# A change to a kernel

A Trainium2 kernel in raw Bass. Each change is traced through the code before it is run; then its result is given, and at the end why.

## The kernel

This version passes the check below. Parts that the changes do not touch are left out, as marked.

~~~python
from contextlib import ExitStack
import concourse.bass as bass
from concourse import mybir
F32 = mybir.dt.float32
I32 = mybir.dt.int32
BF16 = mybir.dt.bfloat16
U32 = mybir.dt.uint32
F32R = mybir.dt.float32r
ALU = mybir.AluOpType
ACT = mybir.ActivationFunctionType
AX = mybir.AxisListType
P = 128
BIG = 1.0e30
EPS = 1e-5
SLOPE = 0.2
def build(nc, x, src, dst, gW, att_src, att_dst, g_bias, gW_res, ln1_g, ln1_b, ln2_g, ln2_b,
          f_w1, f_b1, f_w2, f_b2, Wr, br, ln_g, ln_b, W1, b1, W2, b2, out):
    N, D = x.shape
    HEADS, HD = att_src.shape
# ... lines 20 to 23 left out
    NT = -(-N // P)
    NB = -(-NT // 4)
    EB = 256
    NEB = dst.shape[0] // EB
    WIN = NT + 1
    GS = 8
    NG = -(-(NEB + NT - 1) // GS)
    NSTEP = NG * GS
    NK = -(-NSTEP // P)
    GT = 2 * GS
# ... lines 34 to 44 left out
    with ctx:
        pe, dve, act, pool, sp = nc.tensor, nc.vector, nc.scalar, nc.gpsimd, nc.sync
        def sem(name):
            return ctx.enter_context(nc.semaphore(name))
# ... lines 49 to 55 left out
            return tensor[:, offset:offset + size].rearrange(
                f"p ({' '.join(names)}) -> p {' '.join(names)}", **{n: d for n, d in zip(names, shape)})
        def tiles_of(b):
            return min(4, NT - 4 * b)
        def rows_of(b):
            return slice(4 * b * P, (4 * b + tiles_of(b)) * P)
        node_table = dram("node_table", [NT * P, ROW])
        residual = dram("residual", [NT * P, D])
        turned = dram("turned", [NT, P, D])
        step_new = dram("step_new", [NK * P, EB])
        step_last = dram("step_last", [NK * P, EB])
        expert_rows = dram("expert_rows", [E * CAP + SLOT, XROW])
        step_win = dram("step_win", [NK * P, 1], I32)
        WSZ = KC * HID
        PIECE = 512
        NPIECE = 2 * WSZ // PIECE
        split_w = dram("split_w", [E + 1, 2, 2, P, WSZ])
        bank = [ctx.enter_context(nc.psum_tensor(f"bank{i}", [P, 512], F32)) for i in range(8)]
        def keep(name, shape, dt=F32):
            return ctx.enter_context(nc.sbuf_tensor(name, shape, dt))
        ident = keep("ident", [P, P])
        iota_row = keep("iota_row", [P, P])
        iota16 = keep("iota16", [P, P], BF16)
        ident16 = keep("ident16", [P, P], BF16)
        ones = keep("ones", [P, P])
        neg_half = keep("neg_half", [P, 8])
        norm_bufs = [[keep(f"{name}{i}", shape) for name, shape in (("stats", [P, 4, 6]), ("mv", [P, 4, 2]), ("rstd", [P, 4]))]
                     for i in range(2)]
        filled = keep("filled", [P, E])
        wr_sb = keep("wr_sb", [P, KC, E])
        br_b = keep("br_b", [P, E])
        g2 = keep("g2", [P, 2, KC])
        fb1 = keep("fb1", [P, MC])
        epar = keep("epar", [P, E, 2 * KC + MC])
        pos = keep("pos", [P, 2, 4, 2], I32)
        slot_number = keep("slot_number", [1, NS], I32)
        fill_id = keep("fill_id", [P, 2], I32)
        win_mem = keep("win_mem", [P, WIN * WROW])
        win = cut(win_mem, 0, WIN, WROW)
        early = ExitStack()
        def sb1(name, shape, dt=F32):
# ... lines 97 to 111 stand in the diff
        xnT = [part(o + i * KC * 512, KC, 512) for i in range(2)]
        o += 2 * KC * 512
        Wc = part(o, KC, D + 2 * HEADS)
        o += KC * (D + 2 * HEADS)
        att = part(o, 2, D)
        att_tmp = part(o + 2 * D, D)
        assert o + 3 * D <= OH0 and KC * P == D
        src_col = sb1("src_col", [P, NK * P, 2], I32)
        dst_col = sb1("dst_col", [P, NK * P, 2])
        last_col = sb1("last_col", [P, NK * P, 2])
        win_row = sb1("win_row", [1, NSTEP], I32)
        win_delta = sb1("win_delta", [1, NG, GS], I32)
        win_word = sb1("win_word", [1, NG], I32)
        g1 = sb1("g1", [P, 2, KC])
        node_sum = [[sb1(f"node_{name}{i}", shape) for name, shape in (("stats", [P, 4, 6]), ("mv", [P, 4, 2]), ("root", [P, 4]))]
                    for i in range(2)]
        Wres = sb1("Wres", [P, KC, D])
        bias_row = sb1("bias_row", [1, D])
        xn_in, res_out = [[sb1(f"{n}{i}", [P, D]) for i in range(2)] for n in ("xn_in", "res_out")]
        PB0 = OH0
        first = part(PB0, NEB).bitcast(I32)
        first_w = part(PB0 + 400, NEB)
        iota_b = part(PB0 + 800, 400).bitcast(I32)
        le = part(PB0 + 1200, NEB)
        rows_i = part(PB0 + 1600, NK, EB).bitcast(I32)
        rows_s = part(PB0 + 1600 + NK * EB, NK, EB)
        rows_d = part(PB0 + 1600 + 2 * NK * EB, NK, EB + 2)
        rows_n = part(PB0 + 1600 + 3 * NK * EB + 16, NK, EB)
        assert PB0 + 1600 + 4 * NK * EB + 16 <= OT0 + 2 * GT * P
        src_f = rows_i[:, :, :].bitcast(F32)
        count = sb1("count", [P, 4 * 5])
        kf, tf, wf = count[:, 0:NK], count[:, NK:2 * NK], count[:, 2 * NK:3 * NK]
        kcol = sb1("kcol", [P, NK], I32)
        tk_i = sb1("tk_i", [P, NK], I32)
        wk_i = sb1("wk_i", [P, NK], I32)
        iota_i = part(OT0 + 2 * GT * P - P, P).bitcast(I32)
        seg_new = [sb1(f"seg_new{i}", [HEADS * GS, EB]) for i in range(2)]
# ... lines 149 to 161 stand in the diff
        score, scale_arg = exponent[:, 0:GT, :], exponent[:, GT:GT + GS, :]
        piece_full = [sb1(f"piece_full{i}", [P, PIECE]) for i in range(2)]
        piece_hi, piece_lo = ([sb1(f"piece_{n}{i}", [P, PIECE], F32R) for i in range(2)] for n in ("hi", "lo"))
        early.close()
        SBUF_END = 229344
        table_at = [SBUF_END]
        def sb4(name, shape, dt=F32):
            size = 4
            for d in shape[1:]:
                size *= d
            table_at[0] -= -(-size // 32) * 32
            return nc.alloc_sbuf_tensor_at(name, shape, dt, offset=table_at[0])
        per_exp = sb4("per_exp", [P, 4, E])
        slot_e = sb4("slot_e", [1, NS, E])
        slot_f = sb4("slot_f", [1, 5, NS])
        slot_i = sb4("slot_i", [1, 3, NS], I32)
        fill_at = sb4("fill_at", [1, E], I32)
        filling = sb4("filling", [P, 2, XROW])
        middle = ExitStack()
        def sb2(name, shape, dt=F32):
            return middle.enter_context(nc.sbuf_tensor(name, shape, dt))
        BUF = GT * ROW
        layer_w2 = sb2("layer_w2", [P, BUF], F32R)
        layer_in = sb2("layer_in", [P, BUF])
        layer_hid = sb2("layer_hid", [P, BUF], F32R)
        layer_w1 = sb2("layer_w1", [P, BUF], F32R)
        assert NG >= NGB and KC * HID * 2 <= BUF and 17 * D <= BUF and MC * 512 <= BUF
        fw1_hi, fw1_lo = [cut(layer_w1, i * KC * HID, KC, HID) for i in range(2)]
        fw2_hi, fw2_lo = [cut(layer_w2, i * MC * D, MC, D) for i in range(2)]
        res_in, x_in = [[cut(layer_in, (8 * s_ + 4 * i) * D, 4, D) for i in range(2)] for s_ in range(2)]
        g2_row = cut(layer_in, 16 * D, D)
        hid_hi = cut(layer_hid, 0, MC, 512)
        layer_rounded = sb2("layer_rounded", [P, MC * 512 + 4 * KC * 512], F32R)
        hid_lo = cut(layer_rounded, 0, MC, 512)
        o = MC * 512
        out_hi, out_lo = [[cut(layer_rounded, o + (2 * s_ + i) * KC * 512, KC, 512) for s_ in range(2)] for i in range(2)]
        o += 4 * KC * 512
        layer_mem = sb2("layer_mem", [P, 16 * D + 4 * D + 2 * KC * 512 + 4 * 512 + 2 * D])
        rows = [cut(layer_mem, 4 * i * D, 4, D) for i in range(4)]
        zrow = cut(layer_mem, 16 * D, 4, D)
        o = 20 * D
# ... lines 203 to 221 left out
        def sb3(name, shape, dt=F32):
            return late.enter_context(nc.sbuf_tensor(name, shape, dt))
        NTB = 6
        eround = sb3("expert_rounded", [P, 8 * WSZ + 4 * MC * SLOT + 4 * KC * SLOT], F32R)
        w1_hi, w1_lo = [[cut(eround, (2 * s_ + i) * WSZ, KC, HID) for i in range(2)] for s_ in range(2)]
        w2_hi, w2_lo = [[cut(eround, (4 + 2 * s_ + i) * WSZ, MC, D) for i in range(2)] for s_ in range(2)]
        o = 8 * WSZ
        ehid_hi, ehid_lo = [[cut(eround, o + (2 * s_ + i) * MC * SLOT, MC, SLOT) for i in range(2)] for s_ in range(2)]
        o += 4 * MC * SLOT
        xin_hi, xin_lo = [[cut(eround, o + (2 * s_ + i) * KC * SLOT, KC, SLOT) for i in range(2)] for s_ in range(2)]
        b2_b = cut(win_mem, 0, E, D)
        expert_mem = sb3("expert_mem", [P, 6 * XROW + 6 * D + 4 * SLOT + KC * SLOT])
        xin = [cut(expert_mem, i * 2 * XROW, 2, XROW) for i in range(3)]
        o = 6 * XROW
        yout = [cut(expert_mem, o + i * 2 * D, 2, D) for i in range(3)]
        o += 6 * D
        ehid_full = [cut(expert_mem, o + i * 2 * SLOT, 2, SLOT) for i in range(2)]
        o += 4 * SLOT
        xin_full = cut(expert_mem, o, KC, SLOT)
        slot_tok, slot_gate = sb3("slot_tok", [P, NTB, 2], I32), sb3("slot_gate", [P, NTB, 2])
        par = [sb3(f"par{i}", [P, 2 * KC + MC]) for i in range(3)]
        late.close()
        const_loaded, small_loaded = sem("const_loaded"), sem("small_loaded")
        pool_const, dve_const, dve_step, act_step, pool_step = (
            sem(n) for n in ("pool_const", "dve_const", "dve_step", "act_step", "pool_step"))
        x_loaded = [sem(f"x_loaded{i}") for i in range(3)]
        win_set = sem("win_set")
        tail_cleared = sem("tail_cleared")
        stats_ready, root_ready, normed = sem("stats_ready"), sem("root_ready"), sem("normed")
        x_turned, xnT_ready = sem("x_turned"), sem("xnT_ready")
        h_made, h_kept, table_written = sem("h_made"), sem("h_kept"), sem("table_written")
        turned_stored = [sem(f"turned_stored{i}") for i in range(2)]
        res_consts, res_made, res_kept = sem("res_consts"), sem("res_made"), sem("res_kept")
        xn_loaded, residual_written = [[sem(f"{n}{i}") for i in range(2)] for n in ("xn_loaded", "residual_written")]
        prep_loaded, steps_located, win_stored = sem("prep_loaded"), sem("steps_located"), sem("win_stored")
        firsts_ready, firsts_spread, counted_steps = sem("firsts_ready"), sem("firsts_spread"), sem("counted_steps")
        rows_gathered, new_ready, last_ready = sem("rows_gathered"), sem("new_ready"), sem("last_ready")
        steps_stored = sem("steps_stored")
        cols_turned, cols_copied, src_as_float = sem("cols_turned"), sem("cols_copied"), sem("src_as_float")
        gathered = [sem(f"gathered{i}") for i in range(NGB)]
        seg_loaded = [sem(f"seg_loaded{i}") for i in range(2)]
# ... lines 263 to 275 stand in the diff
        def nodes_sp():
            load_x(0)
            for k in range(KC):
                sp.dma_start(Wc[:, k, 0:D], gW[k * P:(k + 1) * P, :]).then_inc(const_loaded, 16)
            for s, vec in enumerate((att_src, att_dst)):
                sp.dma_start(att[:, s, :], vec.rearrange("h d -> (h d)").unsqueeze(0).to_broadcast([P, D])).then_inc(const_loaded, 16)
            prep_sp(0)
            with nc.allow_non_contiguous_dma(reason="a few small vectors, one element per partition"):
                sp.dma_start(g1[:, 0, :], ln1_g.rearrange("(k p) -> p k", p=P)).then_inc(const_loaded, 16)
                sp.dma_start(g1[:, 1, :], ln1_b.rearrange("(k p) -> p k", p=P)).then_inc(const_loaded, 16)
            load_x(1)
            for i in range(1, NB + 2):
                if i + 1 < NB:
                    load_x(i + 1)
                if i <= NB:
                    store_turned(i - 1)
                if i >= 2:
                    store_table(i - 2)
                prep_sp(i)
        def store_turned(b):
            n = tiles_of(b)
            sp.wait_ge(xnT_ready, KC * b + KC)
            for k in range(KC):
                sp.dma_start(turned[4 * b:4 * b + n, :, k * P:(k + 1) * P].rearrange("t p c -> p t c"),
                             xnT[b % 2][:, k, 0:n * P].rearrange("p (t c) -> p t c", c=P)).then_inc(turned_stored[b % 2], 16)
        def store_table(b):
            n = tiles_of(b)
            sp.wait_ge(h_kept, 4 * b + n)
            sp.wait_ge(win_set, 2)
            sp.dma_start(node_table[rows_of(b), :].rearrange("(t p) c -> p t c", p=P),
                         win[:, 4 * b:4 * b + n, 0:ROW]).then_inc(table_written, 16)
        def turned_all(eng):
            eng.wait_ge(turned_stored[0], 16 * KC * ((NB + 1) // 2))
            eng.wait_ge(turned_stored[1], 16 * KC * (NB // 2))
        def load_x(b):
            n, buf = tiles_of(b), xs[b % 3]
            if b >= 3:
                sp.wait_ge(x_turned, KC * (b - 3) + KC)
            if b < NB - 1:
                sp.dma_start(buf[:, 0:n, :], x[rows_of(b), :].rearrange("(t p) d -> p t d", p=P)).then_inc(x_loaded[b % 3], 16)
                return
# ... lines 317 to 323 left out
        def step(ins):
            ins.then_inc(dve_step, 1)
            dve_steps[0] += 1
            return dve_steps[0]
# ... lines 328 to 337 left out
        def normalize(j, to, xt, which):
            _, mv, rstd = norm_bufs[which]
            return dve.tensor_scalar(to, xt, mv[:, j, 0:1], rstd[:, j:j + 1], ALU.subtract, ALU.mult)
# ... lines 341 to 367 left out
        def attention_columns():
            dve.wait_ge(const_loaded, 16 * n_const)
            for k in range(KC):
                for s in range(2):
                    t = step(dve.tensor_tensor(att_tmp, Wc[:, k, 0:D], att[:, s, :], ALU.mult))
# ... lines 373 to 381 left out
        def node_stats(b):
# ... lines 383 to 391 left out
            dve.tensor_scalar(mv[:, 0:n, 1], mv[:, 0:n, 1], 1.0 + EPS, EPS * EPS, ALU.mult, ALU.add).then_inc(stats_ready, 1)
        def node_norm(b):
            _, mv, root = node_sum[b % 2]
            dve.wait_ge(root_ready, b + 1)
            for j in range(tiles_of(b)):
                xt = xs[b % 3][:, j, :]
                ins = dve.tensor_scalar(xt, xt, mv[:, j, 0:1], root[:, j:j + 1], ALU.subtract, ALU.mult)
# ... lines 399 to 443 left out
        def nodes_act():
            for i in range(NB + 2):
# ... lines 446 to 456 left out
                if i >= 2:
                    b = i - 2
                    act.wait_ge(win_set, 2)
                    for j in range(tiles_of(b)):
                        w = 4 * b + j
                        act.wait_ge(h_made, w + 1)
                        act.copy(win[:, w, 0:AGG].rearrange("p (h c) -> p h c", c=HC)[:, :, 0:HD],
                                 bank[2 + w % 3][:, 0:D].rearrange("p (h d) -> p h d", d=HD))
                        act.copy(win[:, w, AGG:WROW], bank[2 + w % 3][:, D:D + 2 * HEADS]).then_inc(h_kept, 1)
        dst_rows = dst.rearrange("(b e) -> b e", e=EB)
        src_rows = src.rearrange("(b e) -> b e", e=EB)
# ... lines 468 to 514 left out
        def prep_dve(i):
# ... lines 516 to 539 left out
            if i == 2:
# ... lines 541 to 543 left out
                t = step(dve.tensor_tensor(wf, kf, tf, ALU.subtract))
                dve.wait_ge(dve_step, t)
                dve.tensor_copy(wk_i[:, :], wf).then_inc(steps_located, 1)
                t = step(dve.tensor_scalar(kf, wf, float(P), None, ALU.mult))
                dve.wait_ge(dve_step, t)
            if i == 9:
                wr = win_row[:, :].rearrange("o (g k) -> o g k", k=GS)
                dve.wait_ge(prep_loaded, 32)
                t = step(dve.tensor_tensor(win_delta[:, :, 1:GS], wr[:, :, 1:GS], wr[:, :, 0:1].to_broadcast([1, NG, GS - 1]), ALU.subtract))
# ... lines 553 to 559 left out
            if i == 6:
# ... lines 561 to 563 left out
                for c in range(NK):
                    t = step(dve.tensor_scalar(rows_d[:, c, 1:EB + 1], rows_i[:, c, :], kf[:, c:c + 1], None, ALU.subtract))
                dve.wait_ge(dve_step, t)
                dve.tensor_copy(src_f, rows_s.bitcast(I32)).then_inc(src_as_float, 1)
                for c in range(NK):
                    t = step(dve.tensor_tensor(rows_n[:, c, :], rows_d[:, c, 1:EB + 1], rows_d[:, c, 0:EB], ALU.not_equal))
                dve.wait_ge(dve_step, t)
                dve.tensor_scalar(rows_n, rows_n, -BIG, None, ALU.mult).then_inc(new_ready, 1)
# ... lines 572 to 577 left out
            if i == 9:
                dve.wait_ge(steps_stored, 16)
                for c in range(NK):
                    ins = dve.tensor_tensor(rows_n[:, c, :], rows_d[:, c, 1:EB + 1], rows_d[:, c, 2:EB + 2], ALU.not_equal)
                ins.then_inc(last_ready, 1)
        b_asrc, b_cand, b_edge = bank[0], bank[0], bank[1]
        b_ms = bank[1][:, 16 * GT:16 * GT + 9 * GS]
        b_exp = bank[2][:, 0:(GT + GS) * HEADS].rearrange("p (t h) -> p t h", h=HEADS)
        wgt, scale = b_exp[:, 0:GT, :], b_exp[:, GT:GT + GS, :]
        b_res = bank[3][:, 0:D]
        assert NT <= NG
        n_small = 1 + KC + 3 + 3 * E
        n_table = 16 * NB
        QUART = GT // 4
# ... lines 592 to 599 left out
        def pieces_of(g):
            return range(N_PIECES * g // (NG - 2), N_PIECES * (g + 1) // (NG - 2)) if 0 <= g < NG - 2 else range(0)
# ... lines 602 to 604 left out
        def load_piece(i):
            e, which, q = piece_at(i)
            columns = (HID, D)[which]
            whole, part = (1, columns // PIECE) if columns >= PIECE else (PIECE // columns, 1)
            at, width = q // part * whole, min(columns, PIECE)
            if i >= 2:
                sp.wait_ge(piece_low, i - 1)
            sp.dma_start(piece_full[i % 2][:, :].rearrange("p (k c) -> p k c", k=whole),
                         W_pieces[which][e][:, at:at + whole, q % part * width:(q % part + 1) * width]).then_inc(piece_loaded[i % 2], 16)
# ... lines 614 to 623 left out
        def high_piece(i):
# ... lines 625 to 628 left out
            act.copy(piece_hi[i % 2][:, :], piece_full[i % 2][:, :]).then_inc(piece_high, 1)
# ... lines 630 to 634 left out
        def edges_pool():
            pool.wait_ge(table_written, n_table)
            pool.wait_ge(cols_copied, 2 * NK * 3)
            for g in range(NG):
                if g == 2:
                    turned_all(pool)
                if g >= NGB:
                    pool.wait_ge(summed, GS * (g - NGB) + GS)
                for t in range(GT):
# ... lines 644 to 647 left out
        def edges_sp():
# ... lines 649 to 668 left out
            for g in range(NG):
                for i in pieces_of(g - 1):
                    store_piece(i)
                    if i + 2 < N_PIECES:
                        load_piece(i + 2)
                if g >= 2:
                    sp.wait_ge(masked, g - 1)
                r = slice(g * GS, (g + 1) * GS)
                sp.dma_start(seg_new[g % 2][:, :], step_new[r, :].unsqueeze(1).to_broadcast([GS, HEADS, EB])).then_inc(seg_loaded[g % 2], 16)
                sp.dma_start(seg_last[g % 2][:, :], step_last[r, :].unsqueeze(1).to_broadcast([GS, HEADS, EB])).then_inc(seg_loaded[g % 2], 16)
                next_residual(g - 2)
            next_residual(NG - 2)
            next_residual(NG - 1)
        def load_xn(w):
            if w >= 2:
                sp.wait_ge(res_made, w - 1)
            sp.dma_start(xn_in[w % 2][:, :], turned[w, :, :]).then_inc(xn_loaded[w % 2], 16)
        def store_residual(w):
            sp.wait_ge(res_kept, w + 1)
            sp.dma_start(residual[w * P:(w + 1) * P, :], res_out[w % 2][:, :]).then_inc(residual_written[w % 2], 16)
        def next_residual(w):
            if 0 <= w < NT:
                store_residual(w)
                if w + 2 < NT:
                    load_xn(w + 2)
        def residual_product(w):
            pe.wait_ge(xn_loaded[w % 2], 16 * (w // 2 + 1))
            pe.wait_ge(oht_ready, 2 * min(w + 1, NG - 1) + 1)
            if w == 0:
                pe.wait_ge(res_consts, 16 * (KC + 1))
            for k in range(KC):
                pe.matmul(b_res, xn_in[w % 2][:, k * P:(k + 1) * P], Wres[:, k, :], start=(k == 0), stop=False)
            pe.matmul(b_res, ones[0:1, :], bias_row[0:1, :], start=False, stop=True).then_inc(res_made, 1)
        def keep_residual(w):
            act.wait_ge(res_made, w + 1)
            if w >= 2:
                act.wait_ge(residual_written[w % 2], 16 * (w // 2))
            act.copy(res_out[w % 2][:, :], b_res).then_inc(res_kept, 1)
        def edges_act():
            act.wait_ge(cols_copied, 2 * NK * 3)
            act.wait_ge(new_ready, 1)
            act.wait_ge(steps_stored, 32)
# ... lines 711 to 720 stand in the diff
                    ins.then_inc(act_step, 1)
                    act.wait_ge(act_step, n + 1)
                    act.activation(o16, o16, ACT.Relu, scale=-1.0, bias=ones[:, 0:1]).then_inc(oh_ready, 1)
                    if n >= 2:
                        act.wait_ge(edge_vals, n - 1)
                    for q in range(2):
                        act.wait_ge(oh_turned, 2 * n + q + 1)
                        act.copy(onehot_t[n % 2][:, q * GT // 2:(q + 1) * GT // 2, :],
                                 bank[3 + q][:, :].bitcast(BF16).rearrange("p (t n) -> p t n", n=P)).then_inc(oht_ready, 1)
                    for i in pieces_of(n):
                        high_piece(i)
                    gb = gath[n % NGB].rearrange("p (k j) c -> p k j c", j=2)
                    act.wait_ge(gathered[n % NGB], 16 * GT * (n // NGB + 1))
                    if n >= 1:
                        act.wait_ge(asrc_turned, n)
                    act.copy(asrc[:, :, :, :], gb[:, :, :, AGG:ROW].rearrange("p k j h -> p j k h")).then_inc(asrc_ready, 1)
                if n < NG:
# ... lines 738 to 747 stand in the diff
                    if g >= 1:
# ... lines 749 to 766 stand in the diff
            pe.wait_ge(dve_const, 3)
            for g in range(-1, NG + 1):
                n = g + 1
                if g >= 1:
# ... lines 771 to 777 stand in the diff
                            pe.wait_ge(oht_ready, 2 * (n - 1) + q + 1)
                        if q == 0 and n >= 2:
                            pe.wait_ge(res_kept, min(n - 1, NT))
                        turned = bank[3 + q][:, :].bitcast(BF16)
                        for j in range(GT // 2):
                            ins = pe.transpose(turned[:, j * P:(j + 1) * P], o16[:, q * GT // 2 + j, :], ident16[:, :])
# ... lines 784 to 802 stand in the diff
                    for j in range(2):
                        ins = pe.transpose(b_cand[:, EB + j * 64:EB + (j + 1) * 64], seg_max[:, j * P:(j + 1) * P], ident[0:64, 0:64])
                    ins.then_inc(cand_turned, 1)
# ... lines 806 to 821 stand in the diff
            pe.wait_ge(weighted, NM * g + piece_of(2 * k + 1) + 1)
            pe.wait_ge(oh_wide, g + 1)
            if at >= 3:
                pe.wait_ge(added, at - 2)
            for j in range(2):
                ins = pe.matmul(bank[5 + at % 3][:, 0:AGG], onehot[g % 2][:, 2 * k + j, :], gath[g % NGB][:, 2 * k + j, 0:AGG],
                                start=(j == 0), stop=(j == 1))
            ins.then_inc(summed, 1)
        def edges_dve():
            words = {}
            def window(g, k):
                if g not in words:
                    words[g] = dve.value_load(win_word[0:1, g:g + 1], min_val=0, max_val=(1 << 27) - 1)
                w = words[g] & 63
                if k:
                    w = w + ((words[g] >> (3 + 3 * k)) & 7)
                return nc.s_assert_within(w, 0, WIN - 1, skip_runtime_bounds_check_because="a step's window is at most WIN - 1")
            def node_chain(g):
                ms = b_ms[:, 0:9 * GS].rearrange("p (k c) -> p k c", c=9)
                window(g, 0)
                dve.wait_ge(maxima_made, g + 1)
                t = step(dve.tensor_scalar(absent[:, :], ms[:, :, HEADS], BIG, -BIG, ALU.mult, ALU.add))
                dve.wait_ge(dve_step, t)
                dve.tensor_tensor(newm[:, :, :], ms[:, :, 0:HEADS], absent[:, :].unsqueeze(2).to_broadcast([P, GS, HEADS]), ALU.add).then_inc(maxima_read, 1)
                dve.wait_ge(maxima_read, g + 1)
                for k in range(GS):
                    w = window(g, k)
                    if k:
                        dve.wait_ge(dve_step, t)
                    t = step(dve.tensor_copy(old[:, k, :], win[:, w, AGG:WROW]))
                    yield
                    dve.wait_ge(dve_step, t)
                    t = step(dve.tensor_tensor(win[:, w, AGG:ROW], win[:, w, AGG:ROW], newm[:, k, :], ALU.max))
                    yield
                dve.wait_ge(dve_step, t)
                if g >= 1:
                    dve.wait_ge(edge_vals, g)
                step(dve.tensor_tensor(newm[:, :, :], newm[:, :, :], old[:, :, 0:HEADS], ALU.max))
                t = step(dve.tensor_copy(nodeval[:, :, 0:HEADS], old[:, :, HEADS:2 * HEADS]))
                yield
                dve.wait_ge(dve_step, t)
                for m in (newm[:, :, :], old[:, :, 0:HEADS]):
# ... lines 864 to 893 stand in the diff
            for g in range(-1, NG + 1):
                n = g + 1
                if g >= 0:
                    small = node_chain(g) if g < NG else iter(())
                    next(small, None)
                    for k in range(GS if g >= 1 else 0):
                        p, at = g - 1, (g - 1) * GS + k
                        if k < QUART:
                            messages(p, 3 + k)
                            next(small, None)
                        w = window(p, k)
                        acc = win[:, w, 0:AGG]
                        acc_h = acc.rearrange("p (h c) -> p h c", c=HC)
                        dve.wait_ge(weights_ready, p + 1)
                        if at:
                            dve.wait_ge(added, at)
                        t_scaled = step(dve.tensor_tensor(acc_h, acc_h, scale[:, k, :].unsqueeze(2).to_broadcast([P, HEADS, HC]), ALU.mult))
                        next(small, None)
                        dve.wait_ge(dve_step, t_scaled)
                        dve.wait_ge(summed, at + 1)
                        dve.tensor_tensor(acc, acc, bank[5 + at % 3][:, 0:AGG], ALU.add).then_inc(added, 1)
                        next(small, None)
                    for _ in small:
                        pass
                if n < NG:
                    for i in pieces_of(n):
                        low_piece(i)
                    dve.wait_ge(asrc_turned, n + 1)
                    dve.wait_ge(seg_loaded[n % 2], 32 * (n // 2 + 1))
                    if n >= 1:
                        dve.wait_ge(cand_turned, n)
                    dve.tensor_tensor_scan(seg_max[:, :], seg_new[n % 2][:, :], b_asrc[0:HEADS * GS, 0:EB], -BIG, ALU.add, ALU.max).then_inc(scanned, 1)
                    dve.wait_ge(scanned, n + 1)
                    dve.tensor_tensor(seg_max[:, :], seg_max[:, :], seg_last[n % 2][:, :], ALU.mult).then_inc(masked, 1)
                if 0 <= g < NG:
                    gb = gath[g % NGB]
                    ev = b_edge[:, 0:16 * GT].rearrange("p (t c) -> p t c", c=16)
                    dve.wait_ge(edge_vals, g + 1)
                    dve.wait_ge(gathered[g % NGB], 16 * GT * (g // NGB + 1))
                    if g >= 1:
                        dve.wait_ge(weights_ready, g)
                    t = step(dve.tensor_tensor(score[:, :, :], gb[:, :, AGG:ROW], ev[:, :, 0:HEADS], ALU.add))
                    dve.wait_ge(dve_step, t)
# ... lines 937 to 954 stand in the diff
            [sem(f"{n}{i}") for i in range(2)] for n in ("res_loaded", "rows_loaded", "x1_written", "dispatched"))
        tail2_cleared = sem("tail2_cleared")
        m_stats, m_root, m_scaled, z_stats, z_root, z_scaled = (
            sem(n) for n in ("m_stats", "m_root", "m_scaled", "z_stats", "z_root", "z_scaled"))
        res_used, merged, out_turned, outT_ready, out_split, base_ready = (
            sem(n) for n in ("res_used", "merged", "out_turned", "outT_ready", "out_split", "base_ready"))
        hid_made, hid_ready, hid_low, ff_made, x1_ready = (
            sem(n) for n in ("hid_made", "hid_ready", "hid_low", "ff_made", "x1_ready"))
        z_ready, z_used, z_turned, zT_ready = sem("z_ready"), sem("z_used"), sem("z_turned"), sem("zT_ready")
        logits_made, logits_read, probs_shifted, probs_ready = (
            sem(n) for n in ("logits_made", "logits_read", "probs_shifted", "probs_ready"))
        both_ready, gated, counted, places_read, places_ready = (
            sem(n) for n in ("both_ready", "gated", "counted", "places_read", "places_ready"))
        filled_sp, filled_act, filling_ready = sem("filled_sp"), sem("filled_act"), sem("filling_ready")
        HID_BANK = (2, 3, 7)
        def z_at(b):
            return (2, 5, 6) if b < NB - 1 else (3, 7, 7)
        def is_batch(b):
            return 0 <= b < NB
        END_TILES = NT - 4 * (NB - 2)
        batch_sizes = [4] * (NB - 2) + [END_TILES - END_TILES // 2, END_TILES // 2]
        def batch_tiles(b):
            return batch_sizes[b]
        def tiles_before(b):
            return sum(batch_sizes[:b])
        def batch_rows(b):
            return slice(tiles_before(b) * P, tiles_before(b + 1) * P)
        def low(eng, lo, full, hi):
            return eng.tensor_tensor(lo, full, hi.bitcast(F32), ALU.subtract)
        def split_product(out_ap, stationary, moving, start, stop):
            (s_hi, s_lo), (m_hi, m_lo) = stationary, moving
            pe.matmul(out_ap, s_hi, m_lo, start=start, stop=False)
            pe.matmul(out_ap, s_lo, m_hi, start=False, stop=False)
            return pe.matmul(out_ap, s_hi, m_hi, start=False, stop=stop)
        def x1_stored(eng, b):
            eng.wait_ge(x1_written[b % 2], 16 * (b // 2 + 1))
        def layer_sp():
            pieces_stored(sp, N_PIECES)
            sp.wait_ge(summed, GS * (NG - 3))
            for i, to in enumerate((fw1_hi, fw1_lo)):
                sp.dma_start(to.rearrange("p a b -> p (a b)").bitcast(F32), split_w[E, 0, i, :, :]).then_inc(w1_loaded, 16)
            sp.wait_ge(summed, GS * (NG - 2))
            for i, to in enumerate((fw2_hi, fw2_lo)):
                sp.dma_start(to.rearrange("p a b -> p (a b)").bitcast(F32), split_w[E, 1, i, :, :]).then_inc(w2_loaded, 16)
            sp.wait_ge(summed, GS * (NG - 1))
# ... lines 1000 to 1003 left out
            sp.wait_ge(added, GS * NG)
# ... lines 1005 to 1039 left out
        def layer_act():
            act.wait_ge(small_loaded, 16 * n_small)
            act.wait_ge(added, GS * NG)
# ... lines 1043 to 1081 left out
        def copy_zT(b):
# ... lines 1083 to 1085 left out
            for k in range(KC):
                act.wait_ge(z_turned, KC * b + k + 1)
                act.copy(zT[:, k, 0:n * P], bank[k][:, 0:n * P]).then_inc(zT_ready, 1)
# ... lines 1089 to 1111 left out
        def layer_pool_program():
            pool.wait_ge(added, GS * NG)
# ... lines 1114 to 1144 left out
        def layer_pe():
            pe.wait_ge(small_loaded, 16 * n_small)
            pe.wait_ge(added, GS * NG)
# ... lines 1148 to 1233 left out
        def layer_dve_program():
            dve.wait_ge(small_loaded, 16 * n_small)
            dve.wait_ge(added, GS * NG)
# ... lines 1237 to 1249 left out
            def merge(b):
# ... lines 1251 to 1257 left out
                v(dve.tensor_tensor(rv, wv[:, :, :, 0:HD], rec[:, 0:n, :].unsqueeze(3).to_broadcast([P, n, HEADS, HD]), ALU.mult))
                yield
# ... lines 1260 to 1262 left out
                yield
# ... lines 1264 to 1267 left out
                yield
            def merge_scale(b):
# ... lines 1270 to 1272 left out
                dve.scalar_tensor_tensor(m_nm[:, 0:n], mv[:, 0:n, 0], -1.0, rstd[:, 0:n], ALU.mult, ALU.mult).then_inc(m_scaled, 1)
            def z_statistics(b):
# ... lines 1275 to 1280 left out
                dve.tensor_scalar(z_arg[:, 1, 0:n], var, 1.0 + EPS, EPS * EPS, ALU.mult, ALU.add).then_inc(z_stats, 1)
            def z_scale(b):
                n, mu = batch_tiles(b), norm_bufs[1][1][:, 0:batch_tiles(b), 0]
                dve.wait_ge(z_root, b + 1)
                dve.scalar_tensor_tensor(z_nm[:, :, 0:n], mu.unsqueeze(1).to_broadcast([P, 2, n]), -1.0, z_rs[:, :, 0:n],
                                         ALU.mult, ALU.mult).then_inc(z_scaled, 1)
            def base(b):
# ... lines 1288 to 1291 left out
                v(dve.tensor_tensor(r, r, g2_row.unsqueeze(1).to_broadcast([P, n, D]), ALU.mult))
# ... lines 1293 to 1309 left out
            def gates_shift(b):
# ... lines 1311 to 1317 left out
                dve.tensor_tensor(p, p, tok[:, 0, 0:n].unsqueeze(2).to_broadcast([P, n, E]), ALU.subtract).then_inc(probs_shifted, 1)
            def gates_top(b):
# ... lines 1320 to 1324 left out
                v(dve.tensor_tensor(p, p, tok[:, 0, 0:n].unsqueeze(2).to_broadcast([P, n, E]), ALU.mult))
# ... lines 1326 to 1331 left out
            def gates_rows(b):
# ... lines 1333 to 1337 left out
                if b == NB - 1:
                    v(dve.tensor_scalar(sel[:, n - 1, :, :], sel[:, n - 1, :, :], valid[:, :], None, ALU.mult))
# ... lines 1340 to 1345 left out
                v(dve.tensor_tensor(p, p, both[:, 0:n, :], ALU.mult))
                v(dve.tensor_tensor(win[:, w0:w0 + n, D + 1:XROW], p, tok[:, 1, 0:n].unsqueeze(2).to_broadcast([P, n, E]), ALU.mult))
                dve.tensor_copy(win[:, w0:w0 + n, D:D + 1].bitcast(I32), ids[:, w0:w0 + n].unsqueeze(2)).then_inc(gated, 1)
                dve.wait_ge(gated, b + 1)
            def places(b):
# ... lines 1351 to 1357 left out
                v(dve.tensor_tensor(s2, s2, pl.unsqueeze(2).to_broadcast([P, n, 2, E]), ALU.mult))
# ... lines 1359 to 1363 left out
            def setup():
# ... lines 1365 to 1367 left out
                dve.tensor_scalar(filled[:, :], iota_row[:, 0:E], float(CAP), None, ALU.mult).then_inc(layer_dve, 1)
# ... lines 1369 to 1445 left out
        def experts_sp():
# ... lines 1447 to 1460 left out
            def load_w(j, which, sems):
                for part, to in enumerate((w1_hi, w1_lo) if which == 0 else (w2_hi, w2_lo)):
                    flat = to[j % 2].rearrange("p a b -> p (a b)").bitcast(F32)
                    from_ = split_w[bass.ds(expert[j], 1), which, part, :, :].rearrange("o p c -> (o p) c")
# ... lines 1465 to 1496 left out
        def experts_dve():
# ... lines 1498 to 1503 left out
            v(dve.tensor_scalar(cnt, iota_row[:, 0:E], float(CAP), None, ALU.mult))
            v(dve.tensor_tensor(cnt, filled[:, :], cnt, ALU.subtract))
# ... lines 1506 to 1508 left out
            v(dve.tensor_tensor_scan(upto, slots, ones[:, 0:E], 0.0, ALU.add, ALU.mult))
# ... lines 1510 to 1513 left out
            v(dve.tensor_tensor(slot_e[:, :, :], slot_e[:, :, :], slots[0:1, :].unsqueeze(1).to_broadcast([1, NS, E]), ALU.mult))
            v(dve.tensor_reduce(ss, slot_e[:, :, :], AX.X, ALU.add))
            v(dve.tensor_scalar(su, se, float(E), None, ALU.is_equal))
            v(dve.tensor_tensor(sr, sj, ss, ALU.subtract))
            v(dve.tensor_scalar(sr, sr, float(SLOT), None, ALU.mult))
            v(dve.scalar_tensor_tensor(sr, se, float(CAP), sr, ALU.mult, ALU.add))
            v(dve.tensor_scalar(ss, su, -1.0, 1.0, ALU.mult, ALU.add))
            v(dve.tensor_tensor(sr, sr, ss, ALU.mult))
            v(dve.scalar_tensor_tensor(sr, su, float(E * CAP), sr, ALU.mult, ALU.add))
# ... lines 1523 to 1551 left out
            def result(j):
                if j == 0:
                    dve.wait_ge(b2_loaded, 16)
                for t in range(2):
# ... lines 1556 to 1561 left out
                    dve.tensor_scalar(y, y, slot_gate[:, j % NTB, t:t + 1], None, ALU.mult).then_inc(y_ready, 1)
# ... lines 1563 to 1705 left out
~~~

## The check

Each version is built for the chip and then run in the instruction-level simulator with its race detector on. The run must end, and the outputs must be finite and agree with the reference within bounds. A version can fail by a data race, a semaphore race, a deadlock, NaN or inf, wrong values, a read of memory that it has not written, or a refusal by the build. The simulator fills memory that was never written with NaN and refuses most reads of bytes that still belong to an earlier tile.

## Change 1, to the kernel above

~~~diff
--- before.py
+++ after.py
@@ -97,15 +97,15 @@
             return early.enter_context(nc.sbuf_tensor(name, shape, dt))
         OH0 = NGB * GT * ROW
         OT0 = OH0 + 2 * GT * P
-        edge_mem = sb1("edge_mem", [P, OT0 + 2 * GT * P])
+        edge_mem = sb1("edge_mem", [P, OT0 + 2 * GT * P + GT * P // 2])
         def part(offset, *shape):
             return cut(edge_mem, offset, *shape)
         def half_part(offset):
             return part(offset, GT * P // 2).bitcast(BF16).rearrange("p (t n) -> p t n", n=P)
         gath = [part(i * GT * ROW, GT, ROW) for i in range(NGB)]
         onehot = [part(OH0 + i * GT * P, GT, P) for i in range(2)]
-        onehot16 = [half_part(OT0 + i * GT * P // 2) for i in range(2)]
-        onehot_t = [half_part(OT0 + (2 + i) * GT * P // 2) for i in range(2)]
+        onehot_t = [part(OT0 + i * GT * P, GT, P) for i in range(2)]
+        onehot16 = half_part(OT0 + 2 * GT * P)
         o = 2 * GT * ROW
         xs = [part(o + i * 4 * D, 4, D) for i in range(3)]
         o += 12 * D
@@ -149,13 +149,10 @@
         seg_last = [sb1(f"seg_last{i}", [HEADS * GS, EB]) for i in range(2)]
         seg_max = sb1("seg_max", [HEADS * GS, EB])
         asrc = sb1("asrc", [P, 2, GS, HEADS])
-        cand = sb1("cand", [P, 3, 2, GS, HEADS + 1], BF16)
-        cand_rest = sb1("cand_rest", [P, 2, GS, HEADS])
+        cand = sb1("cand", [P, 2, GS, HEADS + 1])
         old = sb1("old", [P, GS, 2 * HEADS])
         newm = sb1("newm", [P, GS, HEADS])
         nodeval = sb1("nodeval", [P, GS, 2 * HEADS])
-        parts = sb1("parts", [P, 3, GS, 2 * HEADS], BF16)
-        rest = sb1("rest", [P, GS, 2 * HEADS])
         shift0 = sb1("shift0", [P, GS, HEADS])
         absent = sb1("absent", [P, GS])
         exponent = sb1("exponent", [P, GT + GS, HEADS])
@@ -263,13 +260,11 @@
         oh_ready, oh_turned, oht_ready, oh_wide = sem("oh_ready"), sem("oh_turned"), sem("oht_ready"), sem("oh_wide")
         asrc_ready, asrc_turned = sem("asrc_ready"), sem("asrc_turned")
         scanned, masked = sem("scanned"), sem("masked")
-        cand_turned, cand_high, cand_left, cand_middle, cand_split = (
-            sem(n) for n in ("cand_turned", "cand_high", "cand_left", "cand_middle", "cand_split"))
+        cand_turned, cand_ready = sem("cand_turned"), sem("cand_ready")
         maxima_made, maxima_read = sem("maxima_made"), sem("maxima_read")
-        scale_taken, parts_ready = sem("scale_taken"), sem("parts_ready")
+        scale_taken, values_ready = sem("scale_taken"), sem("values_ready")
         edge_vals, scored, weights_ready, weighted = sem("edge_vals"), sem("scored"), sem("weights_ready"), sem("weighted")
         summed, added = sem("summed"), sem("added")
-        edge_setup = sem("edge_setup")
         piece_loaded, piece_stored = ([sem(f"{n}{i}") for i in range(2)] for n in ("piece_loaded", "piece_stored"))
         piece_high, piece_low = sem("piece_high"), sem("piece_low")
         n_const = KC + 4
@@ -711,10 +706,10 @@
             for g in range(-1, NG + 1):
                 n = g + 1
                 if n < NG:
-                    o16 = onehot16[n % 2]
-                    if n >= 2:
-                        act.wait_ge(maxima_made, n - 1)
-                        act.wait_ge(oh_wide, n - 1)
+                    o16 = onehot16
+                    if n >= 1:
+                        act.wait_ge(oh_turned, 2 * n)
+                        act.wait_ge(oh_wide, n)
                     for t in range(GT):
                         k = n * GS + t // 2
                         ins = act.activation(o16[:, t, :], iota16[:, :], ACT.Abs, scale=-1.0, bias=dst_col[:, k, t % 2:t % 2 + 1])
@@ -738,10 +733,10 @@
                     values = b_cand[:, EB:EB + P].rearrange("p (j k h) -> p j k h", j=2, k=GS)
                     if n >= 1:
                         act.wait_ge(maxima_made, n)
-                    act.copy(cand[:, 0, :, :, HEADS:HEADS + 1],
+                    act.copy(cand[:, :, :, HEADS:HEADS + 1],
                              last_col[:, n * GS:(n + 1) * GS, :].rearrange("p k j -> p j k").unsqueeze(3))
                     act.wait_ge(cand_turned, n + 1)
-                    act.copy(cand[:, 0, :, :, 0:HEADS], values).then_inc(cand_high, 1)
+                    act.copy(cand[:, :, :, 0:HEADS], values).then_inc(cand_ready, 1)
                 if 0 <= g < NG:
                     act.wait_ge(scale_taken, g + 1)
                     act.wait_ge(scored, g + 1)
@@ -749,18 +744,9 @@
                         act.wait_ge(weighted, NM * g)
                         act.wait_ge(added, GS * g)
                     act.activation(b_exp, exponent[:, :, :], ACT.Exp).then_inc(weights_ready, 1)
-                if n < NG:
-                    act.wait_ge(cand_left, n + 1)
-                    act.copy(cand[:, 1, :, :, 0:HEADS], cand_rest[:, :, :, :]).then_inc(cand_middle, 1)
                 if 0 <= g < NT:
                     keep_residual(g)
-                if 0 <= g < NG:
-                    act.wait_ge(oh_ready, g + 1)
-                    if g >= 2:
-                        act.wait_ge(summed, GS * (g - 2) + GS)
-                    act.copy(onehot[g % 2], onehot16[g % 2]).then_inc(oh_wide, 1)
         def edges_pe():
-            pe.wait_ge(edge_setup, 1)
             pe.wait_ge(cols_copied, 2 * NK * 3)
             pe.wait_ge(h_kept, NT)
             pe.wait_ge(xnT_ready, KC * NB)
@@ -771,7 +757,7 @@
                     for k in range(GS):
                         sum_step(g - 1, k)
                 if n < NG:
-                    o16 = onehot16[n % 2]
+                    o16 = onehot16
                     pe.wait_ge(oh_ready, n + 1)
                     for q in range(2):
                         if n >= 1:
@@ -784,19 +770,18 @@
                         ins.then_inc(oh_turned, 1)
                     pe.wait_ge(asrc_ready, n + 1)
                     if n >= 1:
-                        pe.wait_ge(cand_left, n)
+                        pe.wait_ge(cand_ready, n)
                     for j in range(2):
                         ins = pe.transpose(b_asrc[0:HEADS * GS, j * P:(j + 1) * P], asrc[:, j, :, :].rearrange("p k h -> p (k h)"), ident[:, :])
                     ins.then_inc(asrc_turned, 1)
                 if 0 <= g < NG:
-                    pe.wait_ge(parts_ready, g + 1)
+                    pe.wait_ge(values_ready, g + 1)
                     pe.wait_ge(oht_ready, 2 * g + 2)
                     if g >= 1:
                         pe.wait_ge(scored, g)
                     for t in range(GT):
-                        for i in range(3):
-                            ins = pe.matmul(b_edge[:, t * 16:(t + 1) * 16], onehot_t[g % 2][:, t, :], parts[:, i, t // 2, :],
-                                            start=(i == 0), stop=(i == 2))
+                        ins = pe.matmul(b_edge[:, t * 16:(t + 1) * 16], onehot_t[g % 2][:, t, :], nodeval[:, t // 2, :],
+                                        start=True, stop=True)
                     ins.then_inc(edge_vals, 1)
                 if n < NG:
                     pe.wait_ge(masked, n + 1)
@@ -806,16 +791,16 @@
                 if 0 <= g < NT:
                     residual_product(g)
                 if n < NG:
-                    pe.wait_ge(cand_split, n + 1)
+                    pe.wait_ge(cand_ready, n + 1)
+                    pe.wait_ge(oh_wide, n + 1)
                     if n >= 1:
                         pe.wait_ge(maxima_read, n)
                     if g >= 0:
                         pe.wait_ge(scored, g + 1)
                     for k in range(GS):
                         for j in range(2):
-                            for i in range(3):
-                                ins = pe.matmul(b_ms[:, k * 9:(k + 1) * 9], o16[:, 2 * k + j, :], cand[:, i, j, k, :],
-                                                start=(i == j == 0), stop=(j == 1 and i == 2))
+                            ins = pe.matmul(b_ms[:, k * 9:(k + 1) * 9], onehot[n % 2][:, 2 * k + j, :], cand[:, j, k, :],
+                                            start=(j == 0), stop=(j == 1))
                     ins.then_inc(maxima_made, 1)
         def sum_step(g, k):
             at = g * GS + k
@@ -864,30 +849,20 @@
                     t = step(dve.tensor_tensor(m, m, nodeval[:, :, 0:HEADS], ALU.add))
                 yield
                 dve.wait_ge(dve_step, t)
-                step(dve.scalar_tensor_tensor(nodeval[:, :, HEADS:2 * HEADS], newm[:, :, :], SLOPE, newm[:, :, :], ALU.mult, ALU.max))
+                dve.scalar_tensor_tensor(nodeval[:, :, HEADS:2 * HEADS], newm[:, :, :], SLOPE, newm[:, :, :], ALU.mult, ALU.max).then_inc(values_ready, 1)
                 t = step(dve.scalar_tensor_tensor(shift0[:, :, :], old[:, :, 0:HEADS], SLOPE, old[:, :, 0:HEADS], ALU.mult, ALU.max))
                 yield
                 dve.wait_ge(dve_step, t)
-                t = step(dve.tensor_copy(parts[:, 0, :, :], nodeval[:, :, :]))
+                dve.wait_ge(values_ready, g + 1)
                 if g >= 1:
                     dve.wait_ge(weights_ready, g)
                 dve.tensor_tensor(scale_arg, shift0[:, :, :], nodeval[:, :, HEADS:2 * HEADS], ALU.subtract).then_inc(scale_taken, 1)
-                yield
-                dve.wait_ge(dve_step, t)
-                t = step(dve.tensor_tensor(rest[:, :, :], nodeval[:, :, :], parts[:, 0, :, :], ALU.subtract))
-                yield
-                dve.wait_ge(dve_step, t)
-                t = step(dve.tensor_copy(parts[:, 1, :, :], rest[:, :, :]))
-                yield
-                dve.wait_ge(dve_step, t)
-                dve.tensor_tensor(parts[:, 2, :, :], rest[:, :, :], parts[:, 1, :, :], ALU.subtract).then_inc(parts_ready, 1)
             def messages(g, m):
                 first_, end = PIECES_M[m]
                 r = slice(first_, end)
                 rows_ = gath[g % NGB][:, r, 0:AGG].rearrange("p t (h c) -> p t h c", c=HC)
                 dve.wait_ge(weights_ready, g + 1)
                 dve.tensor_tensor(rows_, rows_, wgt[:, r, :].unsqueeze(3).to_broadcast([P, end - first_, HEADS, HC]), ALU.mult).then_inc(weighted, 1)
-            dve.memset(cand[:, 1:3, :, :, HEADS:HEADS + 1], 0.0).then_inc(edge_setup, 1)
             dve.wait_ge(table_written, n_table)
             dve.wait_ge(steps_stored, 32)
             dve.wait_ge(dve_step, dve_steps[0])
@@ -937,18 +912,9 @@
                     t = step(dve.scalar_tensor_tensor(score[:, :, :], score[:, :, :], SLOPE, score[:, :, :], ALU.mult, ALU.max))
                     dve.wait_ge(dve_step, t)
                     dve.tensor_tensor(score[:, :, :], score[:, :, :], ev[:, :, HEADS:16], ALU.subtract).then_inc(scored, 1)
-                if n < NG:
-                    values = b_cand[:, EB:EB + P].rearrange("p (j k h) -> p j k h", j=2, k=GS)
-                    dve.wait_ge(cand_high, n + 1)
-                    dve.tensor_tensor(cand_rest[:, :, :, :], values, cand[:, 0, :, :, 0:HEADS], ALU.subtract).then_inc(cand_left, 1)
                 if 0 <= g < NG:
-                    messages(g, 0)
-                if n < NG:
-                    dve.wait_ge(cand_middle, n + 1)
-                    dve.tensor_tensor(cand[:, 2, :, :, 0:HEADS], cand_rest[:, :, :, :], cand[:, 1, :, :, 0:HEADS], ALU.subtract).then_inc(cand_split, 1)
-                if 0 <= g < NG:
-                    messages(g, 1)
-                    messages(g, 2)
+                    for m in range(3):
+                        messages(g, m)
         w1_loaded, w2_loaded, layer_vectors = sem("w1_loaded"), sem("w2_loaded"), sem("layer_vectors")
         layer_pool, layer_dve = sem("layer_pool"), sem("layer_dve")
         res_loaded, rows_loaded, x1_written, dispatched = (
~~~

### Trace

1. The diff, hunk by hunk:
   - SBUF layout: `edge_mem` grows by `GT * P // 2` words. `onehot_t` becomes two fp32 buffers at OT0, and `onehot16` becomes one bf16 buffer behind them.
   - Tiles: `cand` becomes a single fp32 copy. `cand_rest`, `parts` and `rest` go.
   - Semaphores: `cand_high/left/middle/split` become `cand_ready`, `parts_ready` becomes `values_ready`, and `edge_setup` goes.
   - ACT top of group: `o16 = onehot16`, with waits on `oh_turned` and `oh_wide` from n = 1.
   - ACT `cand` copy: fp32, increments `cand_ready`.
   - ACT tail: the `cand_middle` copy is removed, and so is the block with `act.copy(onehot[g % 2], onehot16[g % 2]).then_inc(oh_wide, 1)`. The PE wait on `edge_setup` goes.
   - PE: `o16` renamed; the bank 0 transposes wait on `cand_ready`; edge matmuls are one per t, from `nodeval`; maxima matmuls read `onehot[n % 2]` and `cand`, after a new wait on `oh_wide`.
   - DVE: the three-part splits of `nodeval` and `cand` are removed, `values_ready` is added, and `messages` runs in a plain loop.

2. Layout. GS = 8, so GT = 16 and GT*P = 2048 words. The two fp32 `onehot_t` buffers take OT0 to OT0 + 4096, and `onehot16` takes 1024 words from OT0 + 4096. The new size is OT0 + 4096 + 1024, so everything fits without overlap.
   - `cut` yields [P, 16, 128] for `onehot_t[i]`. The source `bank[3 + q]` as bf16 is 1024 elements, which is 8 tiles of 128, matching the half `q * GT // 2:(q + 1) * GT // 2`.

3. Space. `edge_mem` adds 4096 bytes per partition. With HEADS = 8 (the 16-wide edge columns and 9-wide maxima), `cand` shrinks from 864 to 576, and 512 + 768 + 512 bytes go. The net growth is 2016 bytes. The dimensions and several tile lines are left out, so the total cannot be formed. Nothing printed shows an overflow.

4. Does the `onehot_t` region collide with the preparation scratch? `rows_n` and the others end by OT0 + 2*GT*P. ACT waits for `new_ready` and for `steps_stored` at 32 before its loop, so both step arrays are stored first. `iota_i` still sits in the tail of `onehot_t[1]`, as it did before. `onehot16` lies past all of this. No collision shows.

5. Operand types. `onehot_t`, `nodeval`, `onehot` and `cand` are all fp32, so both new matmuls have two fp32 operands. The edge output is 16 columns per t, 256 in all, and the maxima are 9 per k behind column 256, 72 in all. Both fit in bank 1. Each matmul group is opened and closed before the next one starts in that bank, so the Trainium skill's warning about a second `first_mm` clearing an open group's bits is not met.

6. `nodeval` lifetime. Its upper half ends with `.then_inc(values_ready, 1)`. The lower half was written earlier by `step(...)`, and DVE waited on its count before that instruction. PE waits `values_ready, g + 1`. For the next group, `dve.wait_ge(edge_vals, g)` comes before the lower half is rewritten. The `scale_arg` subtract waits on `values_ready` itself. This closes.

7. `cand` lifetime. ACT waits `maxima_made, n` before rewriting it. `cand_ready` rises on the second of two ACT copies writing disjoint columns, after the flag column copy; ACT's queue is FIFO, but nothing printed waits explicitly on that first copy. This stays a minor doubt.
   - For bank 0, the n-th ACT read of `values` finishes before `cand_ready` reaches n + 1, and PE's next `b_asrc` transposes wait for that count. This closes.

8. `onehot` and `oh_wide`: who writes the buffer and who increments the semaphore now? Before the change both came from the ACT tail block, which is removed with its waits on `oh_ready` and `summed`. Searching what remains:
   - ACT, group top to bottom, is fully printed across the diff and the unchanged lines. The Abs activations increment `act_step`, Relu increments `oh_ready`, the `onehot_t` copies increment `oht_ready`, and then come `high_piece`, `asrc_ready`, `cand_ready`, `weights_ready` and `keep_residual`. There is no `oh_wide`.
   - PE increments `oh_turned`, `asrc_turned`, `edge_vals`, `cand_turned`, `maxima_made`, `summed` and `res_made`. There is no `oh_wide`.
   - DVE's group loop, `node_chain` and `messages` have none.
   - The inner lines of `edges_pool`, and some lines of the piece helpers and of `edges_sp`, are left out. They are untouched by this change, however, and the passing kernel already had one increment per group from ACT, matching `pe.wait_ge(oh_wide, g + 1)` in `sum_step`. A second source there would have let those waits pass early. No hunk adds a replacement anywhere.

9. First trip by hand, g = -1, n = 0, `oh_wide` = 0.
   - ACT skips its new waits because n >= 1 is false. It builds `onehot16`, `oh_ready` goes to 1, PE transposes, `oh_turned` goes to 2, and `oht_ready` goes to 2. `asrc_ready` goes to 1.
   - PE transposes `asrc`, and `asrc_turned` goes to 1. DVE scans and masks, so `masked` goes to 1. PE makes `cand_turned` 1, and ACT makes `cand_ready` 1.
   - PE then meets `pe.wait_ge(cand_ready, n + 1)`, which passes, and `pe.wait_ge(oh_wide, n + 1)`, which needs 1 and sees 0. PE stops there, before any maxima matmul.

10. Second trip, g = 0, n = 1. ACT passes `oh_turned, 2` and stops at `act.wait_ge(oh_wide, n)`, needing 1. DVE enters `node_chain(0)` and stops at `dve.wait_ge(maxima_made, g + 1)`, needing 1, which only PE's blocked matmuls supply. Pool reaches at most its `summed` wait, and SP stops on `masked` or a piece count. No engine left running can raise `oh_wide`. A middle or last trip is never reached.

11. Is the unwritten `onehot` read first? Both readers, the maxima matmuls and `sum_step`, sit behind `oh_wide` waits, so the never-written data stays hidden behind the stall. The doubt in step 7 concerns `cand`, which only the same blocked matmuls read.

12. Ranking. The certain fault, on every schedule, is the removal of the sole printed producer of `oh_wide` while three waits on it remain. It strikes in the first group. An unwritten `onehot` would come second but cannot be reached. A space refusal is possible but unsupported. The forecast is that PE, ACT and DVE wait for ever in the edge phase.

Verdict before the run: it deadlocks (chance of passing: 3 in 100).

### Result

The version deadlocked.

~~~text
DeadlockException: Deadlock detected!
simulate(): machine quiescent with 54 timeline(s) still parked — deadlock:
  core 0 I-15248: parked on SemWait { wait: SyncWait { sync_type: semaphore, id: 158, ant_name: Some("maxima_made"), wait_mode: sem_ge_imm, wait_value: Some(1), wait_reg: None }, receive_overhead_ns: 7 }
  core 0 I-223: parked on SemWait { wait: SyncWait { sync_type: semaphore, id: 172, ant_name: Some("piece_high"), wait_mode: sem_ge_imm, wait_value: Some(2), wait_reg: None }, receive_overhead_ns: 0 }
  core 0 I-35848: parked on SemWait { wait: SyncWait { sync_type: semaphore, id: 151, ant_name: Some("oh_wide"), wait_mode: sem_ge_imm, wait_value: Some(1), wait_reg: None }, receive_overhead_ns: 29 }
[cut]
~~~

## Trying a fix

Steps 8 to 10 found it: `oh_wide` at 1 fits PE's or ACT's wait, `maxima_made` at 1 `node_chain(0)`; `piece_high` at 2 is likely downstream. The list is cut. ACT must widen `onehot16` in group n, before the maxima; waiting until g would come too late.

~~~diff
--- before.py
+++ after.py
@@ -738,4 +738,8 @@
                     act.wait_ge(cand_turned, n + 1)
                     act.copy(cand[:, :, :, 0:HEADS], values).then_inc(cand_ready, 1)
+                    act.wait_ge(oh_ready, n + 1)
+                    if n >= 2:
+                        act.wait_ge(summed, GS * (n - 2) + GS)
+                    act.copy(onehot[n % 2], o16).then_inc(oh_wide, 1)
                 if 0 <= g < NG:
                     act.wait_ge(scale_taken, g + 1)
~~~

Each group again raises `oh_wide` once, before PE's wait for n + 1. PE issues the sums of group n - 2 before the transposes for n, so the new `summed` wait closes no cycle; with `maxima_made` at n it frees `onehot[n % 2]`. The build reached the simulator, so space fits. Risks: `onehot` is now written one trip earlier, over preparation scratch, and the last `keep_residual` no longer precedes the last `oh_wide`. Left-out lines decide both; passing is likelier. Chance of passing: 84 in 100.

The patched version passed the check.

The run confirms the cause; the patched version was not run on a chip. The patch cures the fault and keeps all of change 1. The run does not test the `summed` wait alone. The forecast's "the last `keep_residual` no longer precedes the last `oh_wide`" is true only if NT is at least NG - 1.

## Why change 1 failed

The rule comes from the code: a semaphore at 0 that nothing raises cannot satisfy a `wait_ge` for 1 or more. Before the change, the ACT tail block widened each group and raised `oh_wide` once per group, ahead of the sums that read `onehot`. The Trainium skill's page "Debugging Trainium Hangs" lists unsatisfiable semaphore waits as a cause of hangs, so a chip would hang too (not run).

The trace in hindsight. The decisive work is step 8, which found no remaining producer of `oh_wide`, and step 9, which ran the first trip by hand to PE's wait; step 10 adds the ACT and DVE stops. The left-out helper lines in step 8 were covered by an argument from the old one-per-group count. Step 10 left SP's stop open between two waits; the `piece_high` entry is likely that stop. The build produced a runnable program, which settles the space doubt of step 3. The second fault named, unwritten `onehot`, is absent from the patched version, which writes the buffer before the increment. Step 7's flag-column doubt falls away: `cand_ready` rises on the second of the two ACT copies, ACT's queue is FIFO, and PE waits for `cand_ready` before it reads `cand`.

To carry over. When a change removes a block that also held a semaphore's increment, look for another producer of that semaphore and of the buffer it guards, and run the first trip with the count at 0 against every wait kept or added.
